# A change to a kernel

A Trainium2 kernel in raw Bass. Each change is traced through the code before it is run; then its result is given, and at the end why.

## The inputs

From the reference program:

~~~python
kernel_name = 'mk_xattn_ffn_d1_seqx_r4_a8d2b6'
~~~

The reference program's inputs, by name, type and shape:

~~~text
x: float32 [16, 256, 256]
ctx_1024: float32 [16, 77, 256]
L0_xattn_w_q: float32 [256, 256]
L0_xattn_b_q: float32 [256]
L0_xattn_w_k: float32 [256, 256]
L0_xattn_b_k: float32 [256]
L0_xattn_w_v: float32 [256, 256]
L0_xattn_b_v: float32 [256]
L0_xattn_w_o: float32 [256, 256]
L0_xattn_b_o: float32 [256]
L0_ffn_router_w: float32 [256, 8]
L0_ffn_gate_w: float32 [8, 256, 1024]
L0_ffn_up_w: float32 [8, 256, 1024]
L0_ffn_down_w: float32 [8, 1024, 256]
~~~

## The kernel

This version passes the check below. Parts that the changes do not touch are left out, as marked.

~~~python
from contextlib import ExitStack
import numpy as np
import concourse.bass as bass
from concourse import mybir
from concourse.alu_op_type import AluOpType as ALU
F32 = mybir.dt.float32
F16 = mybir.dt.float16
I32 = mybir.dt.int32
U32 = mybir.dt.uint32
ACT = mybir.ActivationFunctionType
AX = mybir.AxisListType
P = 128
B, S, D = 16, 256, 256
KS = 77
H, DK = 16, 16
E, F = 8, 1024
T = B * S
KC = D // P
NT = S // P
FC = F // P
HG = 4
UNITS = NT * H // HG
VW = DK + 1
EPS = 1e-5
WS = 32.0
S_SCALE = 1.0 / (WS * WS * 4.0)
H_DOWN = 1.0 / 256.0
TS = 256
TILE = P
LEAST = 4
PAD = LEAST * TILE
TILES = 2 * T // TILE + LEAST * E
REGION = T + PAD
RW = D + E + 1
WCOLS = 3 * KC * F
PIECE = 512
PIECES = WCOLS // PIECE
EARLY_AT = (2, 6)
FIRST_WEIGHTS = (1, 2, 0)
PIECES_AT = (0, 2, 4, 6, 8, 10, 12)
PREPARING = 3
STEPS = 2
FS = FC // STEPS
RSQRT_SEED = 0x5F3759DF
LN_STEPS = 1 + 3 + 9 + 1
LOW_ON_ACT = (0, 1, 2, 3, 4, 5, 6)
ROUTE = 3
STAGES = 6
SCATTER = 2 * NT * 16
HEADS = P // DK
SPREAD = HEADS * 16
class At:
    def __init__(self, plus, reg=None, times=0):
        self.plus, self.reg, self.times = plus, reg, times
    def __add__(self, n):
        return At(self.plus + n, self.reg, self.times)
    def __sub__(self, n):
        return self + (-n)
    def value(self, per, k=0):
        n = per * self.plus + k
        return n if self.reg is None else self.reg * (per * self.times) + n
def after(eng, sem, value):
    if not isinstance(value, int) or value > 0:
        eng.wait_ge(sem, value)
def apart(eng, passed):
    eng.sem_inc(passed, 1)
def build(nc, x, ctx_t, w_q, b_q, w_k, b_k, w_v, b_v, w_o, b_o, router_w, gate_w, up_w, down_w, out):
    rows_dram = nc.dram_tensor("expert_rows", (E * REGION, RW), F32, kind="Internal").ap()
    x_tiles = x.rearrange("(b t p) d -> b p t d", t=NT, p=P)
    out_tiles = out[0:T, :].rearrange("(b t p) d -> b p t d", t=NT, p=P)
    with ExitStack() as stack:
        def sb(name, shape, dt=F32):
            return stack.enter_context(nc.sbuf_tensor(name, shape, dt))
        def bank(name):
            return stack.enter_context(nc.psum_tensor(name, [P, 512], F32))
        def sem(name):
            return stack.enter_context(nc.semaphore(name))
        ident = sb("ident", [P, P])
        ident16 = sb("ident16", [P, P], F16)
        before = sb("before", [P, P], F16)
        ones16 = sb("ones16", [P, P], F16)
        minus16 = sb("minus16", [P, P], F16)
        expert_i = sb("expert_i", [P, E], I32)
        expert_f = sb("expert_f", [P, E])
        region_i = sb("region_i", [P, E], I32)
        token_i = sb("token_i", [P, NT], I32)
        pads = sb("pads", [P, LEAST, RW])
        w_stage = sb("w_stage", [P, 4, KC, D])
        w_hi = sb("w_hi", [P, 4, KC, D], F16)
        w_lo = sb("w_lo", [P, 4, KC, D], F16)
        r_stage = sb("r_stage", [P, KC, E])
        r_hi = sb("r_hi", [P, KC, E], F16)
        r_lo = sb("r_lo", [P, KC, E], F16)
        bq = sb("bq", [P, KC])
        bk = sb("bk", [P, KC])
        bq32 = sb("bq32", [P, KC])
        bk32 = sb("bk32", [P, KC])
        bv = sb("bv", [KS, D])
        bv32 = sb("bv32", [KS, D])
        bo = sb("bo", [1, D])
        bo_wide = sb("bo_wide", [1, D])
        bo_parts = sb("bo_parts", [DK + DK + 1, D], F16)
        row_ones = sb("row_ones", [DK + DK + 1, P], F16)
        xin = sb("xin", [P, NT, D])
        xn = sb("xn", [P, NT, D])
        ln_stats = sb("ln_stats", [P, 2 * NT, 6])
        ln_mv = sb("ln_mv", [P, 2 * NT, 2])
# ... lines 108 to 134 left out
        x2t = sb("x2t", [P, KC, 2, S], F16)
        rows = sb("rows", [P, 2, NT, RW])
        expl = sb("expl", [P, NT, E])
        top = sb("top", [P, NT, E])
# ... lines 139 to 147 left out
        slot_f = sb("slot_f", [P, NT, 2])
        slot_u = sb("slot_u", [P, 2, NT, 2], U32)
        count_f = sb("count_f", [1, E])
        tiles_f = sb("tiles_f", [1, E])
# ... lines 152 to 179 left out
        ps_xt = banks[6][:, 0:KC * TILE].bitcast(F16).rearrange("p (c l s) -> p c l s", c=KC, l=2)
        passed = sem("passed")
        w_in = [sem(f"w_in{n}") for n in range(4)]
        r_in = sem("r_in")
# ... lines 184 to 203 left out
        k_part = sem("k_part")
        v_part = sem("v_part")
        kd_ready = sem("kd_ready")
        kd_clear = sem("kd_clear")
        s_made = sem("s_made")
        max_ready = sem("max_ready")
        shifted = sem("shifted")
        exp_ready = sem("exp_ready")
        p_turned = sem("p_turned")
        pt_hi_ready = sem("pt_hi_ready")
        p_rest = sem("p_rest")
        lo_by_act = sem("lo_by_act")
        lo_by_dve = sem("lo_by_dve")
        pv_made = sem("pv_made")
        inv_ready = sem("inv_ready")
        att_ready = sem("att_ready")
        at_turned = sem("at_turned")
        at_hi_ready = sem("at_hi_ready")
        at_lo_ready = sem("at_lo_ready")
        o_made = sem("o_made")
        bo_ready = sem("bo_ready")
        x2_ready = sem("x2_ready")
        x_summed = sem("x_summed")
        x2_summed = sem("x2_summed")
        ln = sem("ln")
        x2n_ready = sem("x2n_ready")
        x2_turned = sem("x2_turned")
        x2t_ready = sem("x2t_ready")
        logits_made = sem("logits_made")
        route = sem("route")
        route_w = sem("route_w")
        route_s = sem("route_s")
        ones_set = sem("ones_set")
        token_ready = sem("token_ready")
        shift_ready = sem("shift_ready")
        expl_ready = sem("expl_ready")
        both_ready = sem("both_ready")
        ranks_made = sem("ranks_made")
        cw_ready = sem("cw_ready")
        slots_ready = sem("slots_ready")
        row_hi_ready = sem("row_hi_ready")
        row_ready = sem("row_ready")
        scattered = sem("scattered")
        x2_out = sem("x2_out")
        counted = sem("counted")
        tables_ready = sem("tables_ready")
        pad_out = sem("pad_out")
        raw_in = sem("raw_in")
        raw_free = sem("raw_free")
        xg_turned = sem("xg_turned")
        xg_ready = sem("xg_ready")
        tail_kept = sem("tail_kept")
        gu_made = sem("gu_made")
        silu_ready = sem("silu_ready")
        h_ready = sem("h_ready")
        h_hi_ready = sem("h_hi_ready")
        h_lo_ready = sem("h_lo_ready")
        y_made = sem("y_made")
        meta_ready = sem("meta_ready")
        y_ready = sem("y_ready")
        added = sem("added")
        e_scaled = sem("e_scaled")
        e_hi_ready = sem("e_hi_ready")
        e_lo_ready = sem("e_lo_ready")
        block = stack.enter_context(nc.Block())
        def load_expert(eng, e):
            for m, w in enumerate((gate_w, up_w)):
                eng.dma_start(e_stage[:, m * KC * F:(m + 1) * KC * F].rearrange("p (c f) -> p c f", c=KC),
                              w[bass.ds(e, 1), :, :].rearrange("a (c p) f -> p (a c) f", p=P)).then_inc(e_in, 16)
            eng.dma_start(e_stage[:, 2 * KC * F:].rearrange("p (c d) -> p c d", c=FC),
                          down_w[bass.ds(e, 1), :, :].rearrange("a (c p) d -> p (a c) d", p=P)).then_inc(e_in, 16)
        def spread_key(eng, par, h):
            own = slice(h * DK, (h + 1) * DK)
            eng.dma_start(k_diag[own, par, :, :, h, :], k_parts[own]).then_inc(kd_ready, 16)
        def batches(eng, body, in_between=None):
            for first in range(STAGES):
                body(*[At(first - stage) if first >= stage else None for stage in range(STAGES)])
            with eng.Fori(0, (B - STAGES) // 2) as k:
                for odd in range(2):
                    body(*[At(STAGES + odd - stage, k, 2) for stage in range(STAGES)])
            if in_between:
                in_between()
            for first in range(B, B + STAGES - 1):
                body(*[At(first - stage) if first - stage < B else None for stage in range(STAGES)])
        def early_pieces(n):
            first, end = EARLY_AT
            per = PIECES // (end - first)
            if n and n.reg is None and first <= n.plus < end:
                return range((n.plus - first) * per, (n.plus - first + 1) * per)
            return ()
        def unit(c, b, a, u):
            at, v = (c, u + UNITS) if u < 0 else (b, u) if u < UNITS else (a, u - UNITS)
            return (at, v) if at else None
        def low_done(eng, i, u):
            back, v = divmod(u, UNITS)
            on_act = v in LOW_ON_ACT
            done = [w for w in range(v + 1) if (w in LOW_ON_ACT) == on_act]
            per = len(LOW_ON_ACT) if on_act else UNITS - len(LOW_ON_ACT)
            after(eng, lo_by_act if on_act else lo_by_dve, i.value(per, per * back + len(done)))
        def of_act(u):
            return len([w for w in LOW_ON_ACT if w <= u])
        def pieces_at(j, s):
            n = j * STEPS + s
            return range(PIECES_AT[n], PIECES_AT[n + 1])
        def tile_count(eng, e):
            return eng.value_load(tiles_i[0:1, e:e + 1], min_val=LEAST, max_val=T // TILE)
        @block.sync
        def _(sp):
            weights = (w_q, w_k, w_v, w_o)
            def load_weight(n):
                sp.dma_start(w_stage[:, n, :, :], weights[n].rearrange("(c p) e -> p c e", p=P)).then_inc(w_in[n], 16)
# ... lines 315 to 325 left out
            def load_a(j):
                after(sp, xn_ready, j.value(NT))
                sp.dma_start(xin[:], x_tiles[bass.ds(j.value(1), 1)].rearrange("a p t d -> p (a t) d")).then_inc(x_in, 16)
                after(sp, cx_lo_ready, j.value(1))
                sp.dma_start(cx[:], ctx_t[bass.ds(j.value(1), 1)].rearrange("a (c p) k -> p (a c) k", p=P)).then_inc(cx_in, 16)
            def store_c(j):
                after(sp, x2_ready, j.value(1, 1))
                sp.dma_start(out_tiles[bass.ds(j.value(1), 1)].rearrange("a p t d -> p (a t) d"), x2[:]).then_inc(x2_out, 16)
            def load_c(j):
                after(sp, x2_ready, j.value(1))
                sp.dma_start(xres[:], x_tiles[bass.ds(j.value(1), 1)].rearrange("a p t d -> p (a t) d")).then_inc(xres_in, 16)
            def spread_keys(j, heads=range(HEADS)):
                after(sp, k_part, j.value(2, 2))
                apart(sp, passed)
                after(sp, s_made, j.value(UNITS, -UNITS))
                apart(sp, passed)
                for h in heads:
                    spread_key(sp, j.plus % 2, h)
            def round_of(j):
                load_a(j)
                spread_keys(j - 1)
                store_c(j - 3)
                load_c(j - 2)
            load_a(At(1))
            sp.wait_ge(kd_clear, 2)
            spread_keys(At(0), range(HEADS // 2))
            load_expert(sp, 0)
            load_a(At(2))
            spread_keys(At(1))
            round_of(At(3))
            with sp.Fori(0, (B - 4) // 2) as k:
                for odd in range(2):
                    round_of(At(4 + odd, k, 2))
            spread_keys(At(B - 1))
            for j in range(B - 3, B):
                store_c(At(j))
                if j + 1 < B:
                    load_c(At(j + 1))
            def pad_expert(e):
                at = sp.value_load(pad_i[0:1, e:e + 1], min_val=0, max_val=E * REGION - PAD)
                sp.dma_start(rows_dram[bass.ds(at, PAD), :].rearrange("(s p) w -> p s w", p=P),
                             pads[:]).then_inc(pad_out, 16)
            sp.wait_ge(tables_ready, 3)
            sp.wait_ge(const_ready, 9)
            pad_expert(0)
            sp.wait_ge(scattered, SCATTER * B)
            sp.wait_ge(pad_out, 16)
            sp.dma_start(raw[:], rows_dram[0:TILE, :]).then_inc(raw_in, 16)
            first = 0
            for e in range(E):
                n = tile_count(sp, e)
                if e + 1 < E:
                    pad_expert(e + 1)
                with sp.Fori(1, n) as j:
                    at = sp.snap(e * REGION + j * TILE)
                    sp.wait_ge(raw_free, first + j)
                    apart(sp, passed)
                    sp.dma_start(raw[:], rows_dram[bass.ds(at, TILE), :]).then_inc(raw_in, 16)
                first = sp.snap(first + n)
                if e + 1 < E:
                    sp.wait_ge(raw_free, first)
                    apart(sp, passed)
                    sp.wait_ge(pad_out, (e + 2) * 16)
                    sp.dma_start(raw[:], rows_dram[(e + 1) * REGION:(e + 1) * REGION + TILE, :]).then_inc(raw_in, 16)
            sp.wait_ge(raw_in, first * 16)
            apart(sp, passed)
            sp.wait_ge(x2_out, 16 * B)
            sp.wait_ge(added, first * 16 + 16)
            apart(sp, passed)
        @block.tensor
        def _(pe):
            def three(dst, a_hi, a_lo, b_hi, b_lo, chunks, ends=True):
                for c in range(chunks):
                    pe.matmul(dst, a_hi(c), b_hi(c), start=c == 0, stop=False)
                    pe.matmul(dst, a_hi(c), b_lo(c), start=False, stop=False)
                    mm = pe.matmul(dst, a_lo(c), b_hi(c), start=False, stop=ends and c == chunks - 1)
                return mm
            def first_use(j, sem, value):
                if j.reg is None and j.plus == 0:
                    pe.wait_ge(sem, value)
            def turn_x(j):
                after(pe, xn_ready, j.value(NT, NT))
                after(pe, kv_full, j.value(KC + 1, KC + 1))
                for t in range(NT):
                    for c in range(KC):
                        mm = pe.transpose(ps_a[:, c * S + t * P:c * S + (t + 1) * P], xn[:, t, c * P:(c + 1) * P], ident[:])
                mm.then_inc(xt_turned, 1)
            def project_kv(j):
# ... lines 414 to 430 left out
            def score(i, par, u):
                t, v = divmod(u, UNITS // NT)
                m, half = divmod(v, 2)
                if u == 0:
                    after(pe, q_lo_ready, i.value(KC, KC))
# ... lines 436 to 441 left out
            def turn_probs(i, u):
                after(pe, exp_ready, i.value(UNITS, u + 1))
                low_done(pe, i, u - 2)
                for h in range(HG):
                    mm = pe.matmul(ps_probs[u % 2][0:KS, h * P:(h + 1) * P], probs[:, u % 2, h, :], ident[:], is_transpose=True,
                                   start=h == 0, stop=h == HG - 1)
                mm.then_inc(p_turned, 1)
            def take_high(i, u):
                after(pe, pt_hi_ready, i.value(UNITS, u + 1))
                pe.matmul(ps_probs[u % 2][0:KS, :], minus16[0:KS, 0:KS], pt_hi[:, u % 2, :],
                          start=False, stop=True, skip_group_check=True).then_inc(p_rest, 1)
            def weigh_values(i, par, u):
                t, v = divmod(u, UNITS // NT)
                if u == 0:
                    after(pe, v_part, i.value(2, 2))
# ... lines 457 to 465 left out
            def turn_att(j):
                after(pe, att_ready, j.value(NT, NT))
                after(pe, x2_ready, j.value(1))
                for t in range(NT):
                    for c in range(KC):
                        mm = pe.transpose(ps_c[:, c * S + t * P:c * S + (t + 1) * P], att[:, t, c * P:(c + 1) * P], ident[:])
                mm.then_inc(at_turned, 1)
# ... lines 473 to 482 left out
            def turn_x2(r, par):
                after(pe, row_ready, r.value(2, 2))
                after(pe, slots_ready, r.value(1))
                parts = rows[:, par, :, 0:D].bitcast(F16)
                for c in range(KC):
                    for l in range(2):
                        for t in range(NT):
                            mm = pe.transpose(ps_x2t[:, c, l, t * P:(t + 1) * P],
                                              parts[:, t, l * D + c * P:l * D + (c + 1) * P], ident16[:])
                mm.then_inc(x2_turned, 1)
# ... lines 493 to 500 left out
            def ranks(r):
                after(pe, both_ready, r.value(1, 1))
                pe.matmul(ps_ranks[0], before[:], both16[:, 0, :], start=True, stop=True)
                pe.matmul(ps_ranks[1], before[:], both16[:, 1, :], start=True, stop=False)
                pe.matmul(ps_ranks[1], ones16[:], both16[:, 0, :], start=False, stop=True)
                pe.matmul(ps_ranks[2], ones16[:], both16[:, 0, :], start=True, stop=False)
                pe.matmul(ps_ranks[2], ones16[:], both16[:, 1, :], start=False, stop=True).then_inc(ranks_made, 1)
            pe.wait_ge(const_ready, 9)
            def body(n, a, b, c, r, z):
                extra = {0: [(z, ranks)],
                         1: [(a, turn_x), (c, turn_att)],
                         2: [(a, project_q)],
                         3: [(c, project_o)],
                         4: [(r, lambda r: turn_x2(r, r.plus % 2))],
                         5: [(r, router)],
                         7: [(n, project_kv)]}
                for u in range(UNITS):
                    if at := unit(c, b, a, u + 2):
                        score(at[0], at[0].plus % 2, at[1])
                    if (at := unit(c, b, a, u - 1)) and at[1] in LOW_ON_ACT:
                        take_high(*at)
                    if at := unit(c, b, a, u - 2):
                        weigh_values(at[0], at[0].plus % 2, at[1])
                    if b:
                        turn_probs(b, u)
                    for at, stage in extra.get(u, []):
                        if at:
                            stage(at)
            batches(pe, body)
            def turn_rows(g):
                pe.wait_ge(raw_in, g * 16 + 16)
                parts = raw[:, 0:D].bitcast(F16)
                for c in range(KC):
                    for l in range(2):
                        mm = pe.transpose(ps_xt[:, c, l, :], parts[:, l * D + c * P:l * D + (c + 1) * P], ident16[:])
                mm.then_inc(xg_turned, 1)
# ... lines 537 to 583 left out
        def _(act):
            def split_weight(n):
                act.wait_ge(w_in[n], 16)
                act.activation(w_hi[:, n, :, :], w_stage[:, n, :, :], ACT.Copy, scale=WS).then_inc(w_hi_ready, 1)
            def split_later():
                split_weight(3)
                act.wait_ge(r_in, 80)
                act.activation(r_hi[:], r_stage[:], ACT.Copy, scale=WS).then_inc(w_hi_ready, 1)
                act.wait_ge(bias_ready, 6)
            def spread_half():
                act.wait_ge(kd_clear, 2)
                act.wait_ge(k_part, 2)
                for h in range(HEADS // 2, HEADS):
                    spread_key(act, 0, h)
            for n in FIRST_WEIGHTS:
                split_weight(n)
            def split_x(j):
                after(act, xt_turned, j.value(1, 1))
                after(act, q_made, j.value(1))
                act.activation(xt_hi[:].rearrange("p c s -> p (c s)"), ps_a[:], ACT.Copy).then_inc(xt_hi_ready, 1)
            def split_q(j, par):
                after(act, q_made, j.value(1, 1))
                after(act, s_made, j.value(UNITS, -UNITS))
                for m in range(KC):
                    act.activation(q_hi[:, par, m, :], ps_a[:, m * S:(m + 1) * S], ACT.Identity,
                                   bias=bq32[:, m:m + 1]).then_inc(q_hi_ready, 1)
            def exponentials(i, u):
                after(act, shifted, i.value(UNITS, u + 1))
                act.activation(probs[:, u % 2, :, :], probs[:, u % 2, :, :], ACT.Exp, scale=S_SCALE).then_inc(exp_ready, 1)
            def split_probs(i, u):
                after(act, p_turned, i.value(UNITS, u + 1))
                after(act, pv_made, i.value(UNITS, u - 1))
                act.activation(pt_hi[:, u % 2, :], ps_probs[u % 2][0:KS, :], ACT.Copy).then_inc(pt_hi_ready, 1)
            def split_att(j):
                after(act, at_turned, j.value(1, 1))
                after(act, o_made, j.value(1))
                act.activation(at_hi[:].rearrange("p c s -> p (c s)"), ps_c[:], ACT.Copy).then_inc(at_hi_ready, 1)
            def copy_x2(r):
                after(act, x2_turned, r.value(1, 1))
                act.activation(x2t[:].rearrange("p c l s -> p (c l s)"), ps_x2t[:].rearrange("p c l s -> p (c l s)"),
                               ACT.Copy).then_inc(x2t_ready, 1)
            def split_weights(e, parity, n):
                cols = slice(n * PIECE, (n + 1) * PIECE)
                act.activation(e_hi[:, parity, cols], e_stage[:, cols], ACT.Copy, scale=WS).then_inc(e_hi_ready, 1)
            def router_exp(r):
                after(act, shift_ready, r.value(1, 1))
                act.activation(expl[:], expl[:], ACT.Exp, scale=1.0 / WS).then_inc(expl_ready, 1)
            def low_probs(i, u):
                after(act, p_rest, i.value(len(LOW_ON_ACT), of_act(u)))
                act.activation(pt_lo[:, u % 2, :], ps_probs[u % 2][0:KS, :], ACT.Copy).then_inc(lo_by_act, 1)
            def norm(j, which, src, dst, used, per, ready, m):
                after(act, ln, m.value(LN_STEPS, LN_STEPS))
                after(act, used, j.value(per))
                for t in range(NT):
                    at = which * NT + t
                    act.activation(dst[:, t, :], src[:, t, :], ACT.Identity, bias=ln_bias[:, at:at + 1],
                                   scale=ln_rstd[:, at:at + 1]).then_inc(ready, 1)
            def body(n, a, b, c, r, z):
                m = a or (r and r + 3)
                first = a and a.reg is None and a.plus == 0
                second = a and a.reg is None and a.plus == 1
                extra = {0: [(a and not second, lambda _: norm(a, 0, xin, xn, xt_turned, 1, xn_ready, m)),
                             (first, lambda _: split_later())],
                         1: [(a, split_x), (c, split_att), (first, lambda _: spread_half())],
                         2: [(r, lambda j: norm(j, 1, x2, x2n, row_ready, 2, x2n_ready, m))],
                         3: [(a, lambda j: split_q(j, j.plus % 2)),
                             (first, lambda _: norm(n, 0, xin, xn, xt_turned, 1, xn_ready, n))],
                         4: [(r, copy_x2)],
                         7: [(r, router_exp)]}
                for u in range(UNITS):
                    if (at := unit(c, b, a, u - 1)) and at[1] in LOW_ON_ACT:
                        low_probs(*at)
                    if at := unit(c, b, a, u + 1):
                        exponentials(*at)
                    if b:
                        split_probs(b, u)
                    for at, stage in extra.get(u, []):
                        if at:
                            stage(at)
            def load_next():
                act.wait_ge(e_lo_ready, PIECES)
                load_expert(act, 1)
            batches(act, body, load_next)
            def silu_step(g, s):
                act.wait_ge(gu_made, g * STEPS + (s + 1))
                act.activation(g_act[:, s, :], ps_gate[s][:], ACT.Silu, scale=1.0 / WS).then_inc(silu_ready, 1)
                act.wait_ge(h_ready, g * STEPS + (s + 1))
                act.activation(h_hi[:, s * FS:(s + 1) * FS, :].rearrange("p f t -> p (f t)"), h_full[:, s, :],
                               ACT.Copy).then_inc(h_hi_ready, 1)
# ... lines 673 to 693 left out
        def _(dve):
            def twos(ap):
                return ap.unsqueeze(2)
            def low_weight(k, n):
                dve.wait_ge(w_hi_ready, k)
                dve.scalar_tensor_tensor(w_lo[:, n, :, :].rearrange("p c e -> p (c e)"),
                                         w_stage[:, n, :, :].rearrange("p c e -> p (c e)"), WS,
                                         w_hi[:, n, :, :].rearrange("p c e -> p (c e)"), ALU.mult, ALU.subtract).then_inc(w_lo_ready, 1)
            def prepare():
                dve.memset(ln_mv[:], 0.0).then_inc(bias_ready, 1)
                dve.memset(bo_parts[:], 0.0).then_inc(bo_ready, 1)
                dve.memset(row_ones[:], WS).then_inc(bo_ready, 1)
                dve.wait_ge(bias_ready, 1)
            def prepare_first():
# ... lines 708 to 713 left out
                for full, scaled in ((bq, bq32), (bk, bk32), (bv, bv32)):
                    dve.tensor_scalar(scaled[:], full[:], WS, None, ALU.mult).then_inc(bias_ready, 1)
                dve.tensor_scalar(bo_wide[:], bo[:], WS, None, ALU.mult).then_inc(bo_ready, 1)
                dve.wait_ge(bias_ready, 6)
            def prepare_later():
# ... lines 719 to 725 left out
            def sum_x(j, which, src, come, per, ready):
                after(dve, come, j.value(per, per))
                for t in range(NT):
                    ins = dve.bn_stats(ln_stats[:, which * NT + t, :], src[:, t, :])
                ins.then_inc(ready, 1)
            def statistics(m, n, c):
                cols = slice(0 if n else NT, 2 * NT if c else NT)
                var, tmp, rstd, bias, mv = ln_var[:, cols], ln_tmp[:, cols], ln_rstd[:, cols], ln_bias[:, cols], ln_mv[:, cols, :]
                done = 0
                def step(ins):
                    nonlocal done
                    ins.then_inc(ln, 1)
                    done += 1
                def settle():
                    after(dve, ln, m.value(LN_STEPS, done))
                if n:
                    after(dve, x_summed, n.value(1, 1))
                if c:
                    after(dve, x2_summed, c.value(1, 1))
                apart(dve, passed)
                for at in range(2 * NT)[cols]:
                    ins = dve.bn_aggr(ln_mv[:, at, :], ln_stats[:, at, :])
                step(ins)
                yield
                settle()
                step(dve.tensor_scalar(var, mv[:, :, 1], EPS, None, ALU.add))
                yield
                settle()
                step(dve.tensor_scalar(tmp.bitcast(I32), var.bitcast(I32), 1, None, ALU.logical_shift_right))
                yield
                settle()
                if n:
                    after(dve, xn_ready, n.value(NT))
                if c:
                    after(dve, x2n_ready, c.value(NT))
                step(dve.tensor_scalar(rstd.bitcast(I32), tmp.bitcast(I32), -1.0, float(RSQRT_SEED), ALU.mult, ALU.add))
                for _ in range(3):
                    yield
                    settle()
                    step(dve.tensor_tensor(tmp, rstd, rstd, ALU.mult))
                    yield
                    settle()
                    step(dve.scalar_tensor_tensor(tmp, tmp, -0.5, var, ALU.mult, ALU.mult))
                    yield
                    settle()
                    step(dve.scalar_tensor_tensor(rstd, tmp, 1.5, rstd, ALU.add, ALU.mult))
                yield
                settle()
                step(dve.scalar_tensor_tensor(bias, mv[:, :, 0], -1.0, rstd, ALU.mult, ALU.mult))
                assert done == LN_STEPS
            def low_x(j):
                after(dve, xt_hi_ready, j.value(1, 1))
                dve.tensor_tensor(xt_lo[:].rearrange("p c s -> p (c s)"), ps_a[:], xt_hi[:].rearrange("p c s -> p (c s)"),
                                  ALU.subtract).then_inc(xt_lo_ready, 1)
            def full_kv(j):
                after(dve, kv_made, j.value(1, 1))
                after(dve, k_part, j.value(2))
                after(dve, v_part, j.value(2))
                for m in range(KC):
                    dve.tensor_scalar(k_full[:, m, :], ps_a[:, m * KS:(m + 1) * KS], bk32[:, m:m + 1], None,
                                      ALU.add).then_inc(kv_full, 1)
                dve.tensor_tensor(v_full[:], ps_a[0:KS, KC * KS:KC * KS + D], bv32[:], ALU.add).then_inc(kv_full, 1)
            def high_rows(r, par):
                after(dve, x2n_ready, r.value(NT, NT))
                after(dve, scattered, r.value(SCATTER, -SCATTER))
                dve.tensor_copy(rows[:, par, :, 0:D].bitcast(F16)[:, :, 0:D], x2n[:]).then_inc(row_hi_ready, 1)
            def low_q(j, par):
                after(dve, q_hi_ready, j.value(KC, KC))
                for m in range(KC):
                    dve.scalar_tensor_tensor(q_lo[:, par, m, :], ps_a[:, m * S:(m + 1) * S], bq32[:, m:m + 1],
                                             q_hi[:, par, m, :], ALU.add, ALU.subtract).then_inc(q_lo_ready, 1)
            def scores(u):
                return ps_score[u % 2][:, 0:HG * KS].rearrange("p (h k) -> p h k", h=HG)
            def maximum(i, u):
                after(dve, s_made, i.value(UNITS, u + 1))
                dve.tensor_reduce(row_max[:, u % 2, :], scores(u), AX.X, ALU.max).then_inc(max_ready, 1)
            def shift(i, u):
                after(dve, max_ready, i.value(UNITS, u + 1))
                after(dve, p_turned, i.value(UNITS, u - 1))
                dve.tensor_tensor(probs[:, u % 2, :, :], scores(u), twos(row_max[:, u % 2, :]).broadcast_to([P, HG, KS]),
                                  ALU.subtract).then_inc(shifted, 1)
            def low_probs(i, u):
                after(dve, pt_hi_ready, i.value(UNITS, u + 1))
                dve.tensor_tensor(pt_lo[:, u % 2, :], ps_probs[u % 2][0:KS, :], pt_hi[:, u % 2, :],
                                  ALU.subtract).then_inc(lo_by_dve, 1)
            def normalize(i, t):
                heads = ps_att[:, 0:H * VW].rearrange("p (h w) -> p h w", h=H)
                after(dve, pv_made, i.value(UNITS, (t + 1) * UNITS // NT))
                dve.reciprocal(inv_sum[:], heads[:, :, DK]).then_inc(inv_ready, 1)
                after(dve, inv_ready, i.value(NT, t + 1))
                after(dve, at_turned, i.value(1))
                dve.tensor_tensor(att[:, t, :].rearrange("p (h w) -> p h w", h=H), heads[:, :, 0:DK],
                                  twos(inv_sum[:]).broadcast_to([P, H, DK]), ALU.mult).then_inc(att_ready, 1)
            def low_att(j):
                after(dve, at_hi_ready, j.value(1, 1))
                dve.tensor_tensor(at_lo[:].rearrange("p c s -> p (c s)"), ps_c[:], at_hi[:].rearrange("p c s -> p (c s)"),
                                  ALU.subtract).then_inc(at_lo_ready, 1)
            def residual(j):
                after(dve, o_made, j.value(1, 1))
                after(dve, xres_in, j.value(16, 16))
                after(dve, x2_out, j.value(16))
                after(dve, x2n_ready, j.value(NT))
                dve.scalar_tensor_tensor(x2[:].rearrange("p t d -> p (t d)"), ps_c[:], 1.0 / (WS * WS),
                                         xres[:].rearrange("p t d -> p (t d)"), ALU.mult, ALU.add).then_inc(x2_ready, 1)
            def wide(ap):
                return ap.unsqueeze(2).broadcast_to([P, NT, E])
            def route_top(r):
                done = 0
                def step(ins):
                    nonlocal done
                    ins.then_inc(route, 1)
                    done += 1
                def settle():
                    after(dve, route, r.value(ROUTE, done))
                after(dve, logits_made, r.value(1, 1))
                apart(dve, passed)
                for t in range(NT):
                    ins = dve.max(top[:, t, :], ps_logits[:, t, :])
                step(ins)
                yield
                settle()
                dve.tensor_tensor(expl[:], ps_logits, wide(top[:, :, 0]), ALU.subtract).then_inc(shift_ready, 1)
                apart(dve, passed)
                for t in range(NT):
                    ins = dve.max_index(top_at[:, t, :], top[:, t, :], ps_logits[:, t, :])
                step(ins)
                yield
                settle()
                step(dve.tensor_tensor(pick[:], expert_f[:].unsqueeze(1).unsqueeze(2).broadcast_to([P, NT, 2, E]),
                                       top_at[:, :, 0:2].unsqueeze(3).broadcast_to([P, NT, 2, E]), ALU.is_equal))
                yield
                settle()
                dve.tensor_tensor(both16[:], pick[:, :, 0, :], pick[:, :, 1, :], ALU.add).then_inc(both_ready, 1)
            def combine_weights(r, par):
                after(dve, expl_ready, r.value(1, 1))
                done = 0
                def step(ins):
                    nonlocal done
                    ins.then_inc(route_w, 1)
                    done += 1
# ... lines 866 to 874 left out
                after(dve, route_w, r.value(3, done))
                after(dve, row_ready, r.value(2, 2))
                dve.tensor_tensor(rows[:, par, :, D:D + E], weight[:], expl[:], ALU.mult).then_inc(cw_ready, 1)
            def take_slots(r, par):
                after(dve, ranks_made, r.value(1, 1))
                done = 0
                def step(ins):
                    nonlocal done
                    ins.then_inc(route_s, 1)
                    done += 1
                def settle():
                    after(dve, route_s, r.value(4, done))
# ... lines 887 to 889 left out
                step(dve.tensor_tensor(next_row[:], ps_ranks[NT], next_row[:], ALU.add))
                yield
                settle()
                step(dve.tensor_tensor(slot_of[:], pick[:], slot[:].unsqueeze(2).broadcast_to([P, NT, 2, E]), ALU.mult))
                yield
                settle()
                step(dve.tensor_reduce(slot_f[:], slot_of[:], AX.X, ALU.add))
                yield
                settle()
                dve.tensor_copy(slot_u[:, par, :, :], slot_f[:]).then_inc(slots_ready, 1)
            def low_weights(e, parity, n):
                cols = slice(n * PIECE, (n + 1) * PIECE)
                dve.wait_ge(e_hi_ready, e * PIECES + (n + 1))
                dve.scalar_tensor_tensor(e_lo[:, parity, cols], e_stage[:, cols], WS, e_hi[:, parity, cols],
                                         ALU.mult, ALU.subtract).then_inc(e_lo_ready, 1)
            def body(n, a, b, c, r, z):
                m = n or (c and c + 3)
                under_way = []
                def between():
                    for chain in under_way:
                        next(chain, None)
                def finish(chain):
                    for _ in chain:
                        pass
                def start(chain):
                    under_way.append(chain)
                if n and not b:
                    filling(n, a)
                    return
                weights_chain = combine_weights(z, z.plus % 2) if z else None
                slots_chain = take_slots(z, z.plus % 2) if z else None
                inner = {2: [(a, low_x)],
                         3: [(n, lambda j: sum_x(j, 0, xin, x_in, 16, x_summed)),
                             (r, lambda j: high_rows(j, j.plus % 2))],
                         4: [(c, residual)]}
                outer = {0: [(a, full_kv)],
                         1: [(c, lambda j: normalize(j, 1))],
                         2: [(c, low_att)],
                         4: [(c, lambda j: sum_x(j, 1, x2, x2_ready, 1, x2_summed)), (a, lambda j: low_q(j, j.plus % 2)),
                             (m, lambda j: start(statistics(j, n, c)))],
                         5: [(b, lambda j: normalize(j, 0))],
                         6: [(z, lambda j: finish(weights_chain)), (z, lambda j: finish(slots_chain))]}
                starts = {1: [(z, lambda j: start(weights_chain))],
                          2: [(z, lambda j: start(slots_chain))],
                          7: [(r, lambda j: start(route_top(j)))]}
                for u in range(UNITS):
                    for at, stage in starts.get(u, []):
                        if at:
                            stage(at)
                    following = unit(c, b, a, u + 1)
                    if following:
                        maximum(*following)
                        between()
                    if (at := unit(c, b, a, u - 1)) and at[1] not in LOW_ON_ACT:
                        low_probs(*at)
                        between()
                    for at, stage in inner.get(u, []):
                        if at:
                            stage(at)
                            between()
                    if following:
                        shift(*following)
                        between()
                    for at, stage in outer.get(u, []):
                        if at:
                            stage(at)
                            between()
                while under_way:
                    under_way = [chain for chain in under_way if next(chain, False) is None]
            def filling(n, a):
                if not a:
                    prepare()
                    sum_x(n, 0, xin, x_in, 16, x_summed)
                    for _ in statistics(n, n, None):
                        pass
                    prepare_first()
                    return
                full_kv(a)
                prepare_later()
                low_x(a)
                sum_x(n, 0, xin, x_in, 16, x_summed)
                for _ in statistics(n, n, None):
                    pass
                low_q(a, a.plus % 2)
                maximum(a, 0)
                shift(a, 0)
            batches(dve, body)
            dve.wait_ge(slots_ready, B)
            done = 0
            def step(ins):
                nonlocal done
                ins.then_inc(counted, 1)
                done += 1
                dve.wait_ge(counted, done)
# ... lines 984 to 988 left out
            dve.tensor_copy(pad_i[:], next_row[0:1, :]).then_inc(tables_ready, 1)
            dve.tensor_scalar(rest_i[:], tiles_f[:, E - 1:E], -1.0, None, ALU.add).then_inc(tables_ready, 1)
            def take_rows(g):
                dve.wait_ge(xg_turned, g + 1)
                after(dve, gu_made, g * STEPS)
                dve.tensor_copy(xg[:], ps_xt).then_inc(xg_ready, 1)
                after(dve, tail_kept, g)
                dve.tensor_copy(tail_in[:], raw[:, D:RW]).then_inc(raw_free, 1)
            def keep_tail(g):
                dve.wait_ge(raw_free, g + 1)
                after(dve, meta_ready, g * 2)
                dve.tensor_copy(tail[:], tail_in[:]).then_inc(tail_kept, 1)
            def finish(g, e):
                dve.wait_ge(added, g * 16)
                dve.wait_ge(tail_kept, g)
                dve.tensor_copy(tok_row[:], tail[:, E:E + 1].bitcast(U32)).then_inc(meta_ready, 1)
                dve.tensor_copy(w_row[:], tail[:, e:e + 1]).then_inc(meta_ready, 1)
                dve.wait_ge(meta_ready, g * 2)
                dve.wait_ge(y_made, g)
                dve.tensor_scalar(y_sb[:], ps_y[:, 0:D], w_row[:], 8.0 / WS, ALU.mult, ALU.mult).then_inc(y_ready, 1)
            def combine(g, s):
                dve.wait_ge(silu_ready, g * STEPS + (s + 1))
                dve.scalar_tensor_tensor(h_full[:, s, :], ps_up[s][:], H_DOWN, g_act[:, s, :],
                                         ALU.mult, ALU.mult).then_inc(h_ready, 1)
            def low_h(g, s):
                dve.wait_ge(h_hi_ready, g * STEPS + (s + 1))
                dve.tensor_tensor(h_lo[:, s * FS:(s + 1) * FS, :].rearrange("p f t -> p (f t)"), h_full[:, s, :],
                                  h_hi[:, s * FS:(s + 1) * FS, :].rearrange("p f t -> p (f t)"), ALU.subtract).then_inc(h_lo_ready, 1)
            def tile(g, e, e_before, goes_on, pieces=((), ())):
                combine(g, 0)
                if e_before is not None:
                    finish(g, e_before)
                low_h(g, 0)
# ... lines 1022 to 1033 left out
            for e in range(E):
                n = tile_count(dve, e)
                prepare = PREPARING if e + 1 < E else 1
                for j in range(prepare):
                    before_it = e if j else e - 1 if e else None
                    tile(first + j if e == 0 else dve.snap(first + j), e, before_it, True,
                         [pieces_at(j, s) for s in range(STEPS)] if e + 1 < E else ((), ()))
# ... lines 1041 to 1048 left out
        def _(pool):
# ... lines 1050 to 1065 left out
            pool.iota(region_i[:], pattern=[[REGION, E]], base=0, channel_multiplier=0).then_inc(const_ready, 1)
            pool.iota(token_i[:], pattern=[[P, NT]], base=0, channel_multiplier=1).then_inc(const_ready, 1)
            pool.iota(pads[:, :, RW - 1].bitcast(I32), pattern=[[0, LEAST]], base=T, channel_multiplier=1).then_inc(const_ready, 1)
            for par in range(2):
                pool.memset(v_parts[:, par, 0, :, DK:VW], 1.0).then_inc(ones_set, 1)
                pool.memset(v_parts[:, par, 1, :, DK:VW], 0.0).then_inc(ones_set, 1)
            def clear_keys():
                for par in range(2):
                    pool.memset(k_diag[:, par].rearrange("p l c h k -> p (l c h k)"), 0.0).then_inc(kd_clear, 1)
                pool.wait_ge(const_ready, 9)
                pool.wait_ge(ones_set, 4)
                pool.dma_start(out[T:T + TS, :].rearrange("(s p) d -> p s d", p=P), pads[:, 0:TS // P, 0:D]).then_inc(added, 16)
            def split_expert(pieces):
                pool.wait_ge(e_in, 48)
                for n in pieces:
                    cols = slice(n * PIECE, (n + 1) * PIECE)
                    pool.tensor_scalar(e_stage[:, cols], e_stage[:, cols], WS, None, ALU.mult).then_inc(e_scaled, 1)
                    pool.wait_ge(e_scaled, n + 1)
                    pool.tensor_copy(e_hi[:, 0, cols], e_stage[:, cols]).then_inc(e_hi_ready, 1)
                    pool.wait_ge(e_hi_ready, n + 1)
                    pool.tensor_tensor(e_lo[:, 0, cols], e_stage[:, cols], e_hi[:, 0, cols], ALU.subtract).then_inc(e_lo_ready, 1)
            def split_cx(j):
                after(pool, cx_in, j.value(16, 16))
                after(pool, kv_made, j.value(1))
                apart(pool, passed)
                pool.tensor_copy(cx_hi[:], cx[:]).then_inc(cx_hi_ready, 1)
                after(pool, cx_hi_ready, j.value(1, 1))
                pool.tensor_tensor(cx_lo[:], cx[:], cx_hi[:], ALU.subtract).then_inc(cx_lo_ready, 1)
            def split_kv(j, par):
                after(pool, kv_full, j.value(KC + 1, KC + 1))
                after(pool, kd_ready, j.value(SPREAD))
                apart(pool, passed)
                pool.tensor_copy(k_parts[:, 0, :, :], k_full[:]).then_inc(k_part, 1)
                after(pool, k_part, j.value(2, 1))
                pool.tensor_tensor(k_parts[:, 1, :, :], k_full[:], k_parts[:, 0, :, :], ALU.subtract).then_inc(k_part, 1)
                after(pool, pv_made, j.value(UNITS, -UNITS))
                v_heads = v_full[:].rearrange("k (h w) -> k h w", h=H)
                apart(pool, passed)
                pool.tensor_copy(v_parts[:, par, 0, :, 0:DK], v_heads).then_inc(v_part, 1)
                after(pool, v_part, j.value(2, 1))
                pool.tensor_tensor(v_parts[:, par, 1, :, 0:DK], v_heads, v_parts[:, par, 0, :, 0:DK], ALU.subtract).then_inc(v_part, 1)
            def make_rows(j, par):
                after(pool, scattered, j.value(SCATTER, -SCATTER))
                parts = rows[:, par, :, 0:D].bitcast(F16)
                apart(pool, passed)
                pool.tensor_copy(rows[:, par, :, RW - 1].bitcast(I32), token_i[:]).then_inc(row_ready, 1)
                after(pool, row_hi_ready, j.value(1, 1))
                after(pool, row_ready, j.value(2, 1))
                pool.tensor_tensor(parts[:, :, D:2 * D], x2n[:], parts[:, :, 0:D], ALU.subtract).then_inc(row_ready, 1)
                pool.tensor_scalar(token_i[:], token_i[:], float(S), None, ALU.add).then_inc(token_ready, 1)
                after(pool, token_ready, j.value(1, 1))
            def scatter(r, par):
                after(pool, row_ready, r.value(2, 2))
                after(pool, cw_ready, r.value(1, 1))
                after(pool, slots_ready, r.value(1, 1))
                apart(pool, passed)
                for t in range(NT):
                    for k in range(2):
                        pool.indirect_dma_start(rows_dram, bass.IndirectOffsetOnAxis(slot_u[:, par, t, k:k + 1], 0),
                                                rows[:, par, t, :], None).then_inc(scattered, 16)
            def body(n, a, b, c, r, z):
                if a:
                    split_kv(a, a.plus % 2)
                if r:
                    make_rows(r, r.plus % 2)
                if n:
                    split_cx(n)
                if not a:
                    if n:
                        clear_keys()
                if z:
                    scatter(z, z.plus % 2)
                if pieces := early_pieces(n):
                    split_expert(pieces)
            batches(pool, body)
            pool.wait_ge(x2_out, 16 * B)
            pool.wait_ge(tables_ready, 3)
            total = 0
            for e in range(E):
                total = pool.snap(total + tile_count(pool, e))
            with pool.Fori(0, total) as g:
                pool.wait_ge(added, g * 16 + 16)
                pool.wait_ge(y_ready, g + 1)
                apart(pool, passed)
                pool.indirect_dma_start(out, bass.IndirectOffsetOnAxis(tok_row[:], 0),
                                        y_sb[:], None, compute_op=ALU.add).then_inc(added, 16)
def kernel(**inputs):
    import concourse.bacc as bacc
    from concourse.bass_utils import run_bass_kernel_spmd
    g = {n: np.asarray(a) for n, a in inputs.items()}
    turned = lambda a: np.ascontiguousarray(np.swapaxes(a, -1, -2))
    columns = lambda a: a.reshape(KC, P).T
    arrays = {
        "x": np.ascontiguousarray(g["x"].reshape(T, D)),
        "ctx_t": turned(g["ctx_1024"]),
        "w_q": turned(g["L0_xattn_w_q"]), "b_q": columns(g["L0_xattn_b_q"]),
        "w_k": turned(g["L0_xattn_w_k"]), "b_k": columns(g["L0_xattn_b_k"]),
        "w_v": turned(g["L0_xattn_w_v"]), "b_v": g["L0_xattn_b_v"],
        "w_o": turned(g["L0_xattn_w_o"]), "b_o": g["L0_xattn_b_o"],
        "router_w": g["L0_ffn_router_w"], "gate_w": g["L0_ffn_gate_w"],
        "up_w": g["L0_ffn_up_w"], "down_w": g["L0_ffn_down_w"],
    }
    nc = bacc.Bacc("TRN2", target_bir_lowering=False, num_devices=1)
    arrays = {f"in_{n}": np.ascontiguousarray(a) for n, a in arrays.items()}
    args = [nc.dram_tensor(n, a.shape, mybir.dt.from_np(a.dtype), kind="ExternalInput").ap() for n, a in arrays.items()]
    args.append(nc.dram_tensor("out_0", (T + TS, D), F32, kind="ExternalOutput").ap())
    build(nc, *args)
    result = run_bass_kernel_spmd(nc, [arrays], core_ids=[0])
    return result.results[0]["out_0"][0:T].reshape(B, S, D)
~~~

## The check

Each version is built for the chip and then run in the instruction-level simulator with its race detector on. The run must end, and the outputs must be finite and agree with the reference within bounds. A version can fail by a data race, a semaphore race, a deadlock, NaN or inf, wrong values, a read of memory that it has not written, or a refusal by the build. The simulator fills memory that was never written with NaN and refuses most reads of bytes that still belong to an earlier tile.

## Change 1, to the kernel above

~~~diff
--- before.py
+++ after.py
@@ -929,8 +929,7 @@
                              (m, lambda j: start(statistics(j, n, c)))],
                          5: [(b, lambda j: normalize(j, 0))],
                          6: [(z, lambda j: finish(weights_chain)), (z, lambda j: finish(slots_chain))]}
-                starts = {1: [(z, lambda j: start(weights_chain))],
-                          2: [(z, lambda j: start(slots_chain))],
+                starts = {1: [(z, lambda j: start(weights_chain)), (z, lambda j: start(slots_chain))],
                           7: [(r, lambda j: start(route_top(j)))]}
                 for u in range(UNITS):
                     for at, stage in starts.get(u, []):
@@ -1114,27 +1113,38 @@
                 pool.tensor_tensor(parts[:, :, D:2 * D], x2n[:], parts[:, :, 0:D], ALU.subtract).then_inc(row_ready, 1)
                 pool.tensor_scalar(token_i[:], token_i[:], float(S), None, ALU.add).then_inc(token_ready, 1)
                 after(pool, token_ready, j.value(1, 1))
-            def scatter(r, par):
-                after(pool, row_ready, r.value(2, 2))
-                after(pool, cw_ready, r.value(1, 1))
-                after(pool, slots_ready, r.value(1, 1))
+            def scatter(r, par, first, end):
+                if first == 0:
+                    after(pool, row_ready, r.value(2, 2))
+                    after(pool, cw_ready, r.value(1, 1))
+                    after(pool, slots_ready, r.value(1, 1))
                 apart(pool, passed)
-                for t in range(NT):
-                    for k in range(2):
-                        pool.indirect_dma_start(rows_dram, bass.IndirectOffsetOnAxis(slot_u[:, par, t, k:k + 1], 0),
-                                                rows[:, par, t, :], None).then_inc(scattered, 16)
+                for s in range(first, end):
+                    t, k = divmod(s, 2)
+                    pool.indirect_dma_start(rows_dram, bass.IndirectOffsetOnAxis(slot_u[:, par, t, k:k + 1], 0),
+                                            rows[:, par, t, :], None).then_inc(scattered, 16)
+            def landed(r, count):
+                pool.wait_ge(scattered, r.value(SCATTER, 16 * count))
+                apart(pool, passed)
             def body(n, a, b, c, r, z):
                 if a:
                     split_kv(a, a.plus % 2)
+                if z and n:
+                    scatter(z, z.plus % 2, 0, 1)
                 if r:
                     make_rows(r, r.plus % 2)
+                if z and n:
+                    scatter(z, z.plus % 2, 1, 2)
                 if n:
                     split_cx(n)
                 if not a:
                     if n:
                         clear_keys()
-                if z:
-                    scatter(z, z.plus % 2)
+                if z and n:
+                    landed(z, 2)
+                    scatter(z, z.plus % 2, 2, 4)
+                if z and not n:
+                    scatter(z, z.plus % 2, 0, 2 * NT)
                 if pieces := early_pieces(n):
                     split_expert(pieces)
             batches(pool, body)
~~~

### Trace

1. The diff, hunk by hunk.
 - `starts`: the `take_slots` chain on DVE starts at u=1 instead of u=2. It touches `slot_of`, `slot_f`, `next_row`, `slot_u`, `ps_ranks`, `route_s`, `slots_ready`.
 - `scatter`: gains `first, end`; s maps to (t, k) by `divmod(s, 2)`; the three data waits run only when `first == 0`. It touches `rows`, `slot_u`, `rows_dram`, `scattered`.
 - `landed`: a new Pool wait on `scattered` at `SCATTER*r + 16*count`, followed by `apart`.
 - Pool `body`: when z and n both exist, scatter 0 goes ahead of `make_rows(r)`, scatter 1 follows it, and scatters 2 and 3 come after `split_cx(n)` and `landed(z, 2)`. Without n, all four scatters stay at the end.

2. Indices. `SCATTER = 2*2*16 = 64`. For s = 0, 1, 2, 3 the pairs are (0,0), (0,1), (1,0), (1,1), the same four operands as before and in the same order. `body` unpacks n, a, b, c, r, z as stages 0 to 5, so z = r-1 and n = z+5. The first round with z is `first = 5`: z=0, r=1, n=5. The Fori covers rounds 6 to 15, all with z and n. The drain rounds 16 to 20 have z without n. Each z gets exactly four scatters, so the final `SCATTER * B` on SP is still reached. This closes on the counts.

3. Could the earlier slots chain hang DVE? At u=1 its first `next` waits for `ranks_made` z+1. PE runs `ranks(z)` in `extra[0]`, behind `both_ready` z+1, which `route_top` gave in the round before. `slot_u[:, par]` was last read by scatter z-2, and `high_rows(z)` on DVE waited a round earlier for `scattered >= 64(z-1)`, which covers z-2. Lines of `take_slots` and `combine_weights` are left out; four `route_s` increments and three `route_w` increments per round are visible through `r.value(4, done)` and `r.value(3, done)`. The printed dependencies do not block the move.

4. Could Pool now starve PE? Scatter 0 waits for `cw_ready` and `slots_ready` z+1, and `make_rows(r)` stands behind it. PE at u=4 stops in `turn_x2(r)` on `row_ready` 2(r+1). DVE stops at u=3 for nothing from Pool: `high_rows(r)` needs `x2n_ready` and `scattered` 64(r-1). The first DVE call that needs PE beyond u=4 is `normalize(b, 0)` at u=5, which wants `pv_made` 8b+4, given by `weigh_values` of unit 3 at PE's u=5. So both chains must end before that call by `between()` alone.
 Counting `next` calls from u=1: after `maximum`, `shift` and `normalize(c, 1)` make three; u=2 adds four (`maximum`, `low_x`, `shift`, `low_att`); u=3 and u=4 add more. The visible tail of `take_slots` has three yields after the `next_row` step, and one earlier step is hidden, so about four or five calls suffice. The chains are expected to end by about u=2, long before u=5. No cycle shows.

5. `landed(z, 2)`: before it Pool has issued scatters for 0..z-1 (64z) and two of z (32). The value 64z+32 equals everything issued, so only full completion meets it. In round 5 this is 32; in round 6 it is 96; in round 15 (z=10) it is 672. This wait is exact.

6. Now the older waits on the same semaphore. `make_rows(r)` has `after(pool, scattered, j.value(SCATTER, -SCATTER))`, that is 64(r-1) = 64z. Before the change, scatter z was issued behind it, so at most 64z increments existed when it was tested. Now `scatter(z, par, 0, 1)` precedes it, and 64z+16 may be on the way.
 Round 5: the value is 0, so `after` emits no wait. Round 6: z=1, r=2, value 64. Issued by then: four scatters of z=0 (64) plus scatter 0 of z=1 (16), total 80. Round 15: value 640, issued 656.
 Question: is 64z already known complete when scatter 0 of z is issued?

7. Candidates for that guarantee.
 - The previous round's `landed(z-1, 2)` reached 64(z-1)+32, which covers two of the four scatters of z-1; scatters 2 and 3 follow it with no later wait on Pool.
 - `row_ready` 2(z+1) comes from the previous round's `make_rows(z)`, before those scatters were issued.
 - `slots_ready` and `cw_ready` z+1 come from DVE. DVE does wait for 64z in `high_rows(r)`, but at inner u=3, while by step 4 the chains can finish by about u=2, before it; the visible statements contain no wait on `scattered`. The earlier start moves `slots_ready` further ahead of that wait.
 - `split_kv(a)` waits on `kv_full`, `kd_ready`, `k_part`, `pv_made` and `v_part`, none tied to scatters.
 Nothing printed closes the question: scatters 2 and 3 of z-1 can still be in flight when scatter 0 of z is issued.

8. Consequence. With 48 or more from z-1 done, the 16 increments of the new scatter can fill `scattered` to 64z while the last scatter of z-1 is unfinished. The Trainium skill, on DMA, says that a DMA's increments are posted by up to 16 engines that finish independently, and that two DMAs in flight on one semaphore can let a wait pass before the earlier has landed; queue order on Pool is therefore no rescue. The same ambiguity hits `high_rows(r)` on DVE, which waits for the same 64z while scatter 0 can already be counting.
 The bytes at stake are `rows[:, r % 2]`: r and z-1 have the same parity, so the token write and the high-half copy would overwrite rows that the last scatter of z-1 still reads. The wait itself is the broken item, one that different increments can meet; the overwrite is its consequence.

9. Remaining places. `scatter(z, ..., 1, 2)` and `(2, 4)` skip the three waits, but the same Pool queue passed them at `first == 0`. In rounds 16 and later `make_rows(r)` is again ahead of z's scatters. Operands of the indirect DMAs are unchanged and legal for Pool.

10. Weighing. No deadlock is visible, and no space or shape changes. The fault is an ambiguous threshold on `scattered` from round 6 on, present in the ordering itself and not dependent on unlucky timing for a detector to see. The possible data race on `rows` follows from it and ranks below. The forecast is a semaphore race.

Verdict before the run: it fails with a semaphore race (chance of passing: 10 in 100).

### Result

The version failed with a semaphore race.

~~~text
SemaphoreRace: Pool (I-10146) waits for semaphore $168 scattered >= 64, which can be met by Pool (I-10076) (incremented it to 48), Pool (I-10079) (incremented it to 64) and also by Pool (I-10079) (incremented it to 64), Pool (I-10140) (incremented it to 80): on hardware the wait may pass after either.
~~~

## Trying a fix

Steps 6 to 8 found it. Pool I-10146 is `make_rows` with r=2 waiting for 64; I-10076 and I-10079 are z=0's last two scatters, to 48 and 64; I-10140 is z=1's first, to 80. It needs a wait for 64z before scatter 0, which also secures `high_rows`.

~~~diff
--- before.py
+++ after.py
@@ -1125,5 +1125,5 @@
                                             rows[:, par, t, :], None).then_inc(scattered, 16)
             def landed(r, count):
-                pool.wait_ge(scattered, r.value(SCATTER, 16 * count))
+                after(pool, scattered, r.value(SCATTER, 16 * count))
                 apart(pool, passed)
             def body(n, a, b, c, r, z):
@@ -1131,4 +1131,5 @@
                     split_kv(a, a.plus % 2)
                 if z and n:
+                    landed(z, 0)
                     scatter(z, z.plus % 2, 0, 1)
                 if r:
~~~

`landed(z, 0)` waits for 64z when exactly 64z increments were issued, so scatter 0 comes after every increment that `make_rows` and `high_rows` count. For z=0, `after` emits no wait. The new wait depends only on DMAs already issued, so it adds no cycle. The four scatters still add 64. What remains is a fault hidden behind the first, in the left-out start of `take_slots` or in the earlier waits of `scatter`; that weighs less. Chance of passing: 86 in 100.

The patched version passed the check.

The pass bears out the cause, and the patch cures it: all 64z increments have arrived before scatter 0 of z can add one; it was not run on a chip. Scatter 0 keeps its place ahead of `make_rows` but can no longer be in flight beside the last scatters of z-1. A `landed` call right after scatters 2 and 3 would also serve, holding Pool earlier. The change to `after` inside `landed` was not tested alone.

## Why change 1 failed

The rule is the message's: a wait must not be one that different increments can meet. An increment beyond the count is safe if it is ordered after the wait, or after the increments counted.

In the first kernel `scatter` stood after the wait in `make_rows`, and `after(pool, row_hi_ready, j.value(1, 1))` kept it behind `high_rows`.

The harm that step 8 sees for a chip, `rows` overwritten while a scatter still reads it, was not run.

The trace in hindsight. The forecast was right, by the true cause. Steps 6 and 7 decided it: more is issued than the wait asks for, and nothing printed proves the last scatters done.

Step 3 is false in "which covers z-2": in the changed code 64(z-1) can also be reached with the first scatter of z-1, as step 8's own argument shows. Step 4 is false in "DVE stops at u=3 for nothing from Pool": `high_rows` waits for `scattered`, incremented by Pool's DMAs.

The chain counts in steps 4 and 7 lean on left-out lines. The message settles the Pool wait; the ambiguity of the DVE wait and the overwrite of `rows` were not shown by a run. By its code the patched version has neither.

To carry over. When a DMA is moved ahead of a wait on its own semaphore, recount what is issued by that point, and check that the threshold can be met only by the DMAs that it is meant to prove done.
